# A change to a kernel

A Trainium2 kernel in raw Bass. Each change is traced through the code before it is run; then its result is given, and at the end why.

## The inputs

From the reference program:

~~~python
kernel_name = 'mk_flamingo_gated_d1_seqx_r8_d4f94b'
~~~

The reference program's inputs, by name, type and shape:

~~~text
x: float32 [8, 256, 128]
ctx_1024: float32 [8, 1601, 128]
mask_1x1xSxS2_ik0: int32 [1, 1, 256, 1601]
g_xattn: float32 [1]
g_ffn: float32 [1]
L0_xattn_w_q: float32 [128, 128]
L0_xattn_w_k: float32 [128, 128]
L0_xattn_w_v: float32 [128, 128]
L0_xattn_w_o: float32 [128, 128]
L0_ffn_Wg: float32 [128, 8]
L0_ffn_bg: float32 [8]
L0_ffn_W1: float32 [8, 128, 512]
L0_ffn_W2: float32 [8, 128, 512]
L0_ffn_W3: float32 [8, 512, 128]
~~~

## The kernel

This version passes the check below. Parts that the changes do not touch are left out, as marked.

~~~python
from contextlib import ExitStack
import concourse.bass as bass
from concourse import mybir
F32 = mybir.dt.float32
BF16 = mybir.dt.bfloat16
I32 = mybir.dt.int32
U32 = mybir.dt.uint32
ALU = mybir.AluOpType
ACT = mybir.ActivationFunctionType
AX = mybir.AxisListType
P = 128
B, S, D = 8, 256, 128
H, DK = 16, 8
SK = 1601
QT = S // P
NWIN = 4
TILE = 100
# ... lines 18 to 20 left out
E, HID, CAP = 8, 512, 320
HK = HID // P
T = B * S
# ... lines 24 to 29 stand in the diff
SROWS = MAX_ROW + 3
NSET = 3
KPAD = WKEYS + 1
VCOL = 32
# ... lines 34 to 38 left out
class Chain:
    def __init__(self, eng, sem, per, wait=None):
        self.eng, self.sem, self.per, self.wait = eng, sem, per, wait or (lambda eng, s, value: eng.wait_ge(s, value))
    def at(self, b):
        self.base, self.k = b * self.per, 0
        return self
    def next(self, instruction):
        self.k += 1
        instruction.then_inc(self.sem, 1)
        self.wait(self.eng, self.sem, self.base + self.k)
# ... lines 49 to 53 left out
def flamingo_kernel(nc, x, ctx, mask, g_xattn, g_ffn, w_q, w_k, w_v, w_o, w_g, b_g, w1, w2, w3, out):
    slots = nc.dram_tensor("slots", [E * CAP, ROW], F32, kind="Internal").ap()
    kspread = nc.dram_tensor("kspread", [NSET, P, 6, WKEYS], BF16, kind="Internal").ap()
# ... lines 57 to 60 left out
    with ExitStack() as stack:
        def sb(name, shape, dt):
            return stack.enter_context(nc.sbuf_tensor(name, shape, dt))
        def sem(name):
            return stack.enter_context(nc.semaphore(name))
        ident = sb("ident", [P, P], F32)
        identb = sb("identb", [P, P], BF16)
# ... lines 68 to 93 left out
        qparts = sb("qparts", [P, 3, S], BF16)
        qrest = sb("qrest", [P, S], F32)
# ... lines 96 to 100 left out
        xnT = sb("xnT", [P, S], F32)
        valid = sb("valid", [P, 3, QT], F32)
        KSa = sb("KSa", [P, PAIRS * (SK + 3)], BF16)
        QS = sb("QS", [P, NSET, PAIRS, 2, S], BF16)
        VSf = sb("VSf", [P, NSET, 4, H * VCOL], F32)
# ... lines 106 to 114 stand in the diff
        OCT = sb("OCT", [P, S], F32)
        bn2 = sb("bn2", [P, QT, 6], F32)
        mv2 = sb("mv2", [P, QT, 2], F32)
# ... lines 118 to 120 left out
        xn2T = sb("xn2T", [P, S], F32)
# ... lines 122 to 131 left out
        before = sb("before", [P, 3, E], BF16)
# ... lines 133 to 164 left out
        ps_s = [stack.enter_context(nc.psum_tensor(f"ps_s{i}", [P, 512], F32)) for i in range(2)]
        ps_t = [stack.enter_context(nc.psum_tensor(f"ps_t{i}", [P, 1024], F32)) for i in range(2)]
        ps_o = stack.enter_context(nc.psum_tensor("ps_o", [P, 512], F32))
        ps_m = stack.enter_context(nc.psum_tensor("ps_m", [P, 512], F32))
# ... lines 169 to 192 left out
        s_ctxT = sem("ctxT_copied")
        s_k_ps = sem("k_in_psum")
        s_k_hi = sem("k_high")
        s_k_r = sem("k_rest")
# ... lines 197 to 199 left out
        s_v = sem("v_copied")
# ... lines 201 to 207 left out
        s_q_r = sem("q_rest")
# ... lines 209 to 215 left out
        s_mx = sem("maxima_taken")
        s_mgen = sem("general_max_chain")
        s_mp = sem("max_parts_chain")
        s_mT_ps = sem("mT_in_psum")
        s_mT = sem("mT_copied")
        s_mr = sem("max_rows_written")
        s_st = sem("scores_for_exp")
        s_ex = sem("exp_done")
        s_pv = sem("pv_done")
        s_ot = sem("out_copied")
        s_oq = sem("out_turned")
        s_rsum = sem("sums_inverted")
        s_on = sem("out_normed")
# ... lines 229 to 239 left out
        s_lg = sem("logits_made")
# ... lines 241 to 247 left out
        s_pick = sem("place_picked")
# ... lines 249 to 266 left out
        s_settle = sem("nothing")
        class Path:
# ... lines 269 to 272 left out
            def set_of(self, b):
                return 0 if self.general else b % NSET
# ... lines 275 to 283 left out
        padded, general = Path(False), Path(True)
# ... lines 285 to 287 left out
        def wait(eng, s, value):
            if not isinstance(value, int):
                eng.wait_ge(s, value)
                settle(eng)
            elif value > 0:
                eng.wait_ge(s, value)
# ... lines 294 to 299 left out
        def _(eng):
# ... lines 301 to 320 left out
            def stack_k(path, b, i):
                n = b * path.nw + i
                st = path.set_of(b)
# ... lines 324 to 327 left out
                else:
                    wait(eng, s_ks[st], 32 * (b // NSET))
                for r0, parts in ((0, 3), (3, 2), (5, 1)):
                    eng.dma_start(kspread[st, :, r0:r0 + parts, :], kparts[:, 0:parts, :]).then_inc(s_kd, 16)
                eng.wait_ge(s_kd, 48 * (n + 1))
                if not path.general:
                    wait(eng, s_st, H * (b - NSET + 1))
                dst = path.ks(b, i)
                src = kspread[st].rearrange("(s h d) n k -> h (d n) s k", h=2, d=DK)
                for hp in range(2):
                    eng.dma_start(dst[PROWS * hp:PROWS * (hp + 1), :, :], src[hp])\
                       .then_inc(s_ks[i if path.general else st], 16)
            def stack_q(path, b):
                st = path.set_of(b)
                eng.wait_ge(s_q_lo, b + 1)
                if not path.general:
                    wait(eng, s_qs[st], 32 * (b // NSET))
                for r0, parts, part in ((0, 3, 0), (3, 2, 1), (5, 1, 2)):
                    eng.dma_start(qspread[st, :, r0:r0 + parts, :],
                                  qparts[:, part:part + 1, :].broadcast_to([P, parts, S])).then_inc(s_qd, 16)
                eng.wait_ge(s_qd, 48 * (b + 1))
                if not path.general:
                    wait(eng, s_st, H * (b - NSET + 1))
# ... lines 351 to 362 stand in the diff
            def expert_weights(e):
                eng.dma_start(W1S[:, e, :], w1[e]).then_inc(s_expw, 16)
                eng.dma_start(W2S[:, e, :], w2[e]).then_inc(s_expw, 16)
                eng.dma_start(W3S[:, e, :, :], w3[e].rearrange("(k p) d -> p k d", p=P)).then_inc(s_expw, 16)
            def q_ones():
                eng.dma_start(QS[MASK_ROW:MAX_ROW].rearrange("c t s h q -> c (t s h) q"),
                              ones_row[0:1, 0:S].unsqueeze(1).broadcast_to([1, NSET * H, S])).then_inc(s_const, 16)
# ... lines 370 to 372 left out
            with eng.If(fast == 1):
# ... lines 374 to 378 left out
                every = KSa[:, 0:NSET * PAIRS * KPAD].rearrange("p (s k) -> p s k", k=KPAD)
                eng.dma_start(every[MAX_ROW:SROWS], ones_row[0:3, :].unsqueeze(1).broadcast_to([3, NSET * PAIRS, KPAD]))\
                   .then_inc(s_const, 16)
                q_ones()
                eng.wait_ge(s_kbias, 1)
                eng.dma_start(every[MASK_ROW:MAX_ROW, :, 0:WKEYS],
                              keybias[:, :].unsqueeze(1).broadcast_to([1, NSET * PAIRS, WKEYS])).then_inc(s_const, 16)
# ... lines 386 to 404 stand in the diff
                eng.wait_ge(s_rowpat, 2)
                eng.wait_ge(s_fill, NSET)
                quarters = KSa[:, :].rearrange("p (s k) -> p s k", k=(SK + 3) // 4)
                quarter = (SK + 3) // 4
                eng.dma_start(quarters[MAX_ROW:SROWS], ones_row[0:3, 0:quarter].unsqueeze(1)
                              .broadcast_to([3, 4 * PAIRS, quarter])).then_inc(s_const, 16)
                q_ones()
                eng.dma_start(quarters[MASK_ROW:MAX_ROW], zero_row[:, 0:quarter].unsqueeze(1)
                              .broadcast_to([1, 4 * PAIRS, quarter])).then_inc(s_const, 16)
                with eng.Fori(0, B) as b:
                    load_ctx(general, b, 0)
                    load_ctx(general, b, 1)
                    for i in range(NWIN):
                        stack_k(general, b, i)
# ... lines 419 to 425 stand in the diff
                    expert_weights(e)
            with eng.If(fast == 1):
                eng.wait_ge(s_scat[0], 32 * B)
# ... lines 429 to 440 left out
        def _(eng):
            setup = Chain(eng, s_pre, 11).at(0)
# ... lines 443 to 456 left out
            for st in range(NSET):
                eng.memset(VSf[:, st, :, :], 0.0).then_inc(s_vones, 1)
# ... lines 459 to 463 left out
            mp_chain = Chain(eng, s_mp, 6, wait)
            rs2_chain = Chain(eng, s_rs2, 2, wait)
            rt_chain = Chain(eng, s_rt, 19, wait)
            def rstd_of(b):
# ... lines 468 to 470 left out
                c = rs_chain.at(b)
                c.next(eng.tensor_scalar(vareps[:, :], mv[:, :, 1], EPS, None, ALU.add))
                c.next(eng.tensor_tensor(rstd[:, :], vareps[:, :], halfpow[:, :], ALU.pow))
            def split_k(path, b, i):
                n = b * path.nw + i
                wait(eng, s_k_r, n + 1)
                if i >= 1 or not path.general:
                    wait(eng, s_kd, 48 * n)
                eng.tensor_copy(kparts[:, 1, :], krest[:, :]).then_inc(s_k_mid, 1)
                wait(eng, s_k_mid, n + 1)
                eng.tensor_tensor(kparts[:, 2, :], krest[:, :], kparts[:, 1, :], ALU.subtract).then_inc(s_k_lo, 1)
            def split_q(path, b):
                wait(eng, s_q_r, b + 1)
                if not path.general:
                    wait(eng, s_qd, 48 * b)
# ... lines 486 to 505 stand in the diff
                c = rs2_chain.at(b)
                c.next(eng.tensor_scalar(vareps2[:, :], mv2[:, :, 1], EPS, None, ALU.add))
                c.next(eng.tensor_tensor(rstd2[:, :], vareps2[:, :], halfpow[:, :], ALU.pow))
            def route_labels(b, p):
# ... lines 510 to 513 left out
                eng.tensor_tensor(gap[:, :], top[:, :, 1], top[:, :, 0], ALU.subtract).then_inc(s_gap, 1)
                c = rt_chain.at(b)
# ... lines 516 to 551 left out
            fast = eng.value_load(flag[0:1, 0:1], min_val=0, max_val=1)
            with eng.If(fast == 1):
                for b in range(2):
# ... lines 555 to 566 stand in the diff
                        rstd2_of(b - 1)
# ... lines 568 to 574 stand in the diff
                rstd2_of(B - 1)
                scatter(B - 1, (B - 1) % 2, route_labels(B - 1, (B - 1) % 2))
            with eng.Else():
# ... lines 578 to 581 left out
                    eng.memset(VSg[g].rearrange("p t (h c) -> p (t h) c", c=VCOL)[:, :, DK:DK + 1], 1.0).then_inc(s_vg, 1)
                with eng.Fori(0, B) as b:
                    rstd_of(b)
# ... lines 585 to 591 stand in the diff
            sw_chain = Chain(eng, s_sw, 14)
            for e in range(E):
                eng.wait_ge(s_disp[e], 32)
                c = sw_chain.at(e)
                for n, cs in ((P, slice(0, 2)), (64, slice(2, 3))):
# ... lines 597 to 602 left out
                    c.next(eng.tensor_tensor(wt, first_w, second_w, ALU.subtract))
# ... lines 604 to 616 left out
        def _(eng):
# ... lines 618 to 627 left out
            def copy_ctxT(path, b, i):
                n = b * path.nw + i
                eng.wait_ge(s_ctxT_ps, n + 1)
                if i >= 1 or not path.general:
                    wait(eng, s_v_ps, n)
                eng.activation(ctxT[:, :], ps_m[:, 0:WKEYS], ACT.Copy).then_inc(s_ctxT, 1)
            def high_k(path, b, i):
# ... lines 635 to 638 left out
                eng.activation(kparts[:, 0, :], ps_m[:, 0:WKEYS], ACT.Copy).then_inc(s_k_hi, 1)
            def copy_xnT(b):
                eng.wait_ge(s_xnT_ps, b + 1)
                eng.activation(xnT[:, :], ps_m[:, 0:S], ACT.Copy).then_inc(s_xnT, 1)
            def copy_v(path, b, i):
                n = b * path.nw + i
                eng.wait_ge(s_v_ps, n + 1)
                if path.general:
                    eng.wait_ge(s_vg, 4)
                    g = 4 * i
                    dst = VSg[g // 8][:, g % 8:g % 8 + 4, :]
                else:
                    if b < NSET:
                        eng.wait_ge(s_vones, 2 * NSET)
                    wait(eng, s_pv, 4 * (b - NSET + 1))
                    dst = VSf[:, b % NSET, :, :]
                dst = dst.rearrange("p t (h c) -> p (t h) c", c=VCOL)[0:TILE + 1, :, 0:DK]
                src = ps_m[0:TILE + 1, :].rearrange("p (n c) -> p n c", c=DK)
                eng.activation(dst, src, ACT.Copy).then_inc(s_v, 1)
            def high_q(path, b):
                eng.wait_ge(s_q_ps, b + 1)
# ... lines 660 to 670 stand in the diff
                if r >= 2 or not path.general:
                    wait(eng, s_pv, 4 * path.nw * b + r - 1)
                eng.activation(probs[0:TILE + 1, (4 * r + j) % 8, :], ps_t[(4 * r + j) % 2][0:TILE + 1, :], ACT.Exp,
                               scale=SCALE).then_inc(s_ex, 1)
            def copy_o(path, b, u):
                eng.wait_ge(s_pv, path.nw * (4 * b + u + 1))
                if u >= 1 or not path.general:
                    wait(eng, s_oq, 4 * b + u)
                eng.activation(OT[:, :], ps_o[:, 0:S], ACT.Copy).then_inc(s_ot, 1)
            def copy_oc(b):
                eng.wait_ge(s_oc_ps, b + 1)
                eng.activation(OCT[:, :], ps_m[:, 0:S], ACT.Copy).then_inc(s_oc, 1)
            def copy_xn2T(b):
                eng.wait_ge(s_xn2T_ps, b + 1)
                eng.activation(xn2T[:, :], ps_m[:, 0:S], ACT.Copy).then_inc(s_xn2T, 1)
# ... lines 686 to 692 left out
            with eng.If(fast == 1):
                for b in range(2):
                    copy_ctxT(padded, b, 0)
                    high_k(padded, b, 0)
# ... lines 697 to 712 stand in the diff
                            copy_oc(b - 1)
                        if h == 7 and ahead:
                            copy_xnT(b + 2)
                        if h == 9 and ahead:
                            high_q(padded, b + 2)
# ... lines 718 to 726 stand in the diff
                copy_o(padded, B - 1, 3)
                copy_oc(B - 1)
                copy_xn2T(B - 1)
                exp_gap(B - 1)
            with eng.Else():
                for t in range(0, NT, 4):
                    eng.wait_ge(s_bT_ps, t // 4 + 1)
                    eng.activation(biasT[0:TILE + 1, t:t + 4, :].rearrange("p t q -> p (t q)"),
                                   ps_m[0:TILE + 1, :].bitcast(BF16), ACT.Copy).then_inc(s_bT, 1)
                with eng.Fori(0, B) as b:
                    for i in range(NWIN):
                        copy_ctxT(general, b, i)
                        high_k(general, b, i)
# ... lines 740 to 746 stand in the diff
                                exp(general, b, NWIN * u + i, j)
                        copy_o(general, b, u)
# ... lines 749 to 757 left out
            def weighted_rows(e):
# ... lines 759 to 761 left out
                for k, (_, n) in enumerate(CT):
                    eng.activation(orow[0:n, e % 2, k, :], ps_s[e % 2][0:n, D * k:D * (k + 1)], ACT.Copy,
# ... lines 764 to 771 left out
        def _(eng):
            eng.wait_ge(s_pre, 5)
            eng.wait_ge(s_w, 64)
            for n in range(4):
                ins = eng.transpose(ps_m[:, D * n:D * (n + 1)], wraw[:, n, :], ident[:, :])
            ins.then_inc(s_wT_ps, 1)
# ... lines 778 to 785 left out
            def turn_ctx(path, b, i, free):
                wait(eng, *free)
                if path.general:
                    eng.wait_ge(s_ctx[i % 2], 32 * (2 * b + i // 2 + 1))
                    cb = i % 2
                else:
                    eng.wait_ge(s_ctx[b % 2], 32 * (b // 2 + 1))
                    cb = b % 2
                for t in range(4):
                    n = TILE + (t == 3)
                    ins = eng.transpose(ps_m[:, TILE * t:TILE * t + n], C[0:n, cb, t, :], ident[0:n, 0:n])
                ins.then_inc(s_ctxT_ps, 1)
            def project_k(path, b, i):
                eng.wait_ge(s_ctxT, b * path.nw + i + 1)
                eng.matmul(ps_m[:, 0:WKEYS], wT[:, 1, :], ctxT[:, :], start=True, stop=True).then_inc(s_k_ps, 1)
            def turn_xn(b, free):
                wait(eng, *free)
                eng.wait_ge(s_xn, 2 * (b + 1))
                for q in range(QT):
                    ins = eng.transpose(ps_m[:, P * q:P * (q + 1)], xn[:, q, :], ident[:, :])
                ins.then_inc(s_xnT_ps, 1)
            def project_v(path, b, i, free):
                wait(eng, *free)
                eng.wait_ge(s_ctxT, b * path.nw + i + 1)
                for t in range(4):
                    ins = eng.matmul(ps_m[0:TILE + 1, D * t:D * (t + 1)], ctxT[:, TILE * t:TILE * t + TILE + 1],
                                     wT[:, 2, :], start=True, stop=True)
                ins.then_inc(s_v_ps, 1)
            def project_q(b, free):
                wait(eng, *free)
                eng.wait_ge(s_xnT, b + 1)
                eng.matmul(ps_m[:, 0:S], wT[:, 0, :], xnT[:, :], start=True, stop=True).then_inc(s_q_ps, 1)
            def score_for_max(path, b, k):
                i, h, q = k // (2 * H), k // 2 % H, k % 2
                n = 2 * H * path.nw * b + k
                if k % (2 * H) == 0:
                    if path.general:
                        eng.wait_ge(s_ks[i], 32 * (b + 1))
                    else:
                        eng.wait_ge(s_ks[b % NSET], 32 * (b // NSET + 1))
                if k == 0:
                    if path.general:
                        eng.wait_ge(s_qs[0], 32 * (b + 1))
                    else:
                        eng.wait_ge(s_qs[b % NSET], 32 * (b // NSET + 1))
                    eng.wait_ge(s_const, 48)
                if not path.general:
                    wait(eng, s_mx, n - 1)
                elif k >= 2:
# ... lines 835 to 853 stand in the diff
                for t in range(4):
                    ins = eng.matmul(dst[0:TILE + 1, S * t:S * (t + 1)],
                                     path.ks(b, i)[0:SROWS, h // 2, TILE * t:TILE * t + TILE + 1],
                                     QS[0:SROWS, st, h // 2, h % 2, :], start=True, stop=not path.general)
                    if path.general:
# ... lines 859 to 872 stand in the diff
                        ins = eng.matmul(ps_o[VCOL * j:VCOL * (j + 1), 0:S],
# ... lines 874 to 880 stand in the diff
                for q in range(QT):
                    ins = eng.transpose(ps_m[:, P * q:P * (q + 1)], OT[:, P * q:P * (q + 1)], ident[:, :])
                ins.then_inc(s_oq, 1)
            def turn_normed(b, free):
                wait(eng, *free)
                eng.wait_ge(s_on, 4 * (b + 1))
                for q in range(QT):
                    ins = eng.transpose(ps_m[:, P * q:P * (q + 1)], O[:, q, :, :].rearrange("p h d -> p (h d)"), ident[:, :])
                ins.then_inc(s_oc_ps, 1)
            def project_out(b, free):
                wait(eng, *free)
                eng.wait_ge(s_oc, b + 1)
                for q in range(QT):
                    ins = eng.matmul(ps_m[:, D * q:D * (q + 1)], OCT[:, P * q:P * (q + 1)], wT[:, 3, :], start=True, stop=True)
                ins.then_inc(s_y, 1)
            def turn_xn2(b, p, free):
                wait(eng, *free)
                eng.wait_ge(s_xn2, 2 * (b + 1))
                for q in range(QT):
                    ins = eng.transpose(ps_m[:, P * q:P * (q + 1)], rows[:, p, q, 0:D], ident[:, :])
                ins.then_inc(s_xn2T_ps, 1)
            def make_logits(b, free):
                wait(eng, *free)
                eng.wait_ge(s_xn2T, b + 1)
                for q in range(QT):
                    ins = eng.matmul(ps_m[:, E * q:E * (q + 1)], xn2T[:, P * q:P * (q + 1)], wg[:, :], start=True, stop=True)
                ins.then_inc(s_lg_ps, 1)
            def number_tokens(b, free):
                wait(eng, *free)
                eng.wait_ge(s_rt, 19 * b + 8)
                both = QT * E
                eng.matmul(ps_m[:, 0:both], tri[:, :], label[:, :, :].rearrange("p q e -> p (q e)"), start=True, stop=False)
                eng.matmul(ps_m[:, 0:both], onesb[:, :], before[:, 0:QT, :].rearrange("p q e -> p (q e)"),
# ... lines 914 to 918 left out
            with eng.If(fast == 1):
                for b in range(2):
                    turn_ctx(padded, b, 0, (s_q_r, b))
                    project_k(padded, b, 0)
                    turn_xn(b, (s_k_r, b + 1))
                    project_v(padded, b, 0, (s_xnT, b + 1))
# ... lines 925 to 948 stand in the diff
                            turn_xn(b + 2, (s_oc, b) if b else (s_v, 3))
                        if h == 7 and b >= 1:
                            project_out(b - 1, (s_xnT, b + 3) if ahead else (s_oc, b))
                        if h == 8 and ahead:
                            project_q(b + 2, (s_x2, b))
                        if h == 9:
                            turn_out(b, 0, (s_q_r, b + 3) if ahead else (s_x2, b))
                        if h == 10 and b >= 1:
                            turn_xn2(b - 1, (b - 1) % 2, (s_on, 4 * b + 1))
                        if h == 11:
                            turn_out(b, 1, (s_xn2T, b) if b else (s_on, 1))
# ... lines 960 to 974 stand in the diff
                turn_normed(B - 1, (s_on, 4 * B))
                project_out(B - 1, (s_oc, B))
                turn_xn2(B - 1, (B - 1) % 2, (s_x2, B))
                make_logits(B - 1, (s_xn2T, B))
                number_tokens(B - 1, (s_lg, B))
            with eng.Else():
                eng.wait_ge(s_gb, 4)
                for t in range(NT):
                    if t % 4 == 0 and t:
                        eng.wait_ge(s_bT, t // 4)
                    for q in range(QT):
                        ins = eng.transpose(ps_m[0:TILE + 1, :].bitcast(BF16)[:, S * (t % 4) + P * q:S * (t % 4) + P * (q + 1)],
                                            attend[:, q, TILE * t:TILE * t + TILE + 1], identb[:, :])
                    if t % 4 == 3:
                        ins.then_inc(s_bT_ps, 1)
                eng.wait_ge(s_bT, 4)
                with eng.Fori(0, B) as b:
                    for i in range(NWIN):
                        turn_ctx(general, b, i, (s_v, NWIN * b + i) if i else (s_bT, 4))
                        project_k(general, b, i)
                        project_v(general, b, i, (s_k_r, NWIN * b + i + 1))
                    turn_xn(b, (s_v, NWIN * (b + 1)))
# ... lines 997 to 1009 stand in the diff
                    make_logits(b, (s_xn2T, b + 1))
                    number_tokens(b, (s_lg, b + 1))
                    end_of_batch(eng, b)
            def turn_slots(e):
                if e == 0:
                    eng.wait_ge(s_pick, B)
# ... lines 1016 to 1018 left out
                for k, (c0, n) in enumerate(CT):
                    ins = eng.transpose(ps_m[:, c0:c0 + n], disp[0:n, e, k, 0:D], ident[0:n, 0:n])
                ins.then_inc(s_dT_ps, 1)
            def hidden(e, k):
# ... lines 1023 to 1027 left out
                for g, w in enumerate((W1S, W2S)):
                    ins = eng.matmul(ps_t[n % 2][:, 512 * g:512 * g + CAP], w[:, e, P * k:P * (k + 1)],
                                     dispT[:, e % 2, :], start=True, stop=True)
                ins.then_inc(s_h_ps, 1)
            def expert_out(e):
                eng.wait_ge(s_h, HK * (e + 1))
                wait(eng, s_orow, 3 * (e - 1))
                for c, (c0, n) in enumerate(CT):
                    for k in range(HK):
                        ins = eng.matmul(ps_s[e % 2][0:n, D * c:D * (c + 1)], hT[e % 2][:, k, c0:c0 + n], W3S[:, e, k, :],
                                         start=(k == 0), stop=(k == HK - 1))
                ins.then_inc(s_o_ps, 1)
# ... lines 1040 to 1049 left out
        def _(eng):
# ... lines 1051 to 1053 left out
            for st in range(NSET):
                eng.memset(QS[:, st].rearrange("p s h q -> p (s h q)").bitcast(U32), 0).then_inc(s_fill, 1)
            eng.wait_ge(s_wT_ps, 1)
            eng.tensor_copy(wT[:, 0:3, :], ps_m[:, 0:3 * D].rearrange("p (n d) -> p n d", n=3)).then_inc(s_wT, 1)
            eng.wait_ge(s_tanh, 1)
            eng.tensor_scalar(wT[:, 3, :], ps_m[:, 3 * D:4 * D], tanhs[:, 0:1], None, ALU.mult).then_inc(s_wT, 1)
# ... lines 1060 to 1076 left out
            eng.tensor_scalar(keybias[:, :], colsum[:, 1, :], -FAR / S, None, ALU.mult).then_inc(s_kbias, 1)
# ... lines 1078 to 1080 left out
            gmax = Chain(eng, s_mgen, 4 * H * NWIN + 1, wait)
# ... lines 1082 to 1112 left out
            def rest_q(path, b):
# ... lines 1114 to 1116 left out
                eng.tensor_tensor(qrest[:, :], ps_m[:, 0:S], qparts[:, 0, :], ALU.subtract).then_inc(s_q_r, 1)
            def maximum(b, k):
                if k == 0:
                    wait(eng, s_mp, 6 * (b - 1))
                wait(eng, s_sc, 2 * H * b + k + 1)
                eng.tensor_reduce(wmax[:, b % 2, k % 2, k // 2:k // 2 + 1], ps_s[k % 2][:, 0:WKEYS], AX.X, ALU.max)\
                   .then_inc(s_mx, 1)
            def general_maxima(b):
                c = gmax.at(b)
                for k in range(2 * H * NWIN):
                    i, h, q = k // (2 * H), k // 2 % H, k % 2
                    wait(eng, s_sc, 2 * H * NWIN * b + k + 1)
# ... lines 1129 to 1133 left out
            def norm_out(path, b, u, between=None):
                wait(eng, s_oq, 4 * b + u + 1)
                if u >= 1 or not path.general:
                    wait(eng, s_on, 4 * b + u)
                if u == 0 and not path.general:
                    wait(eng, s_oc_ps, b)
                turned = ps_m[:, 0:S].rearrange("p (q j c) -> p q j c", q=QT, c=VCOL)
                eng.reciprocal(rsum[:, :, :], turned[:, :, :, DK]).then_inc(s_rsum, 1)
                if between:
                    maximum(*between)
                wait(eng, s_rsum, 4 * b + u + 1)
                for q in range(QT):
                    ins = eng.tensor_tensor(O[:, q, 4 * u:4 * u + 4, :], turned[:, q, :, 0:DK],
                                            rsum[:, q, :].unsqueeze(2).broadcast_to([P, 4, DK]), ALU.mult)
                    if q == QT - 1:
                        ins.then_inc(s_on, 1)
            def add_out(b):
                wait(eng, s_y, b + 1)
                xb = x_pair(b)
                eng.tensor_tensor(xb, ps_m[:, 0:S].rearrange("p (q d) -> p q d", q=QT), xb, ALU.add).then_inc(s_x2, 1)
# ... lines 1154 to 1166 left out
            def normalise2(b, p):
# ... lines 1168 to 1171 left out
                for q in range(QT):
                    eng.tensor_scalar(rows[:, p, q, 0:D], xb[:, q, :], mv2[:, q, 0:1], rstd2[:, q:q + 1],
                                      ALU.subtract, ALU.mult).then_inc(s_xn2, 1)
            def top_two(b):
# ... lines 1176 to 1178 left out
                eng.tensor_tensor(logits[:, :, :], ps_m[:, 0:QT * E].rearrange("p (q e) -> p q e", q=QT), bg[:, :, :], ALU.add)\
                   .then_inc(s_lg, 1)
                wait(eng, s_lg, b + 1)
# ... lines 1182 to 1189 left out
            def pick_places(b):
                wait(eng, s_seq, b + 1)
                for q in range(QT):
                    ins = eng.tensor_tensor(picked[:, q, :, :], ps_m[:, E * q:E * (q + 1)].unsqueeze(1).broadcast_to([P, 2, E]),
                                            hot[:, q, :, :], ALU.mult)
                    ins.then_inc(s_pickq, 1) if q == 0 else ins.then_inc(s_pick, 1)
                wait(eng, s_pickq, b + 1)
                wait(eng, s_pick, b + 1)
# ... lines 1198 to 1200 left out
            with eng.If(fast == 1):
# ... lines 1202 to 1204 left out
                    rest_k(padded, b, 0)
                    normalise(padded, b)
                    rest_q(padded, b)
# ... lines 1208 to 1221 stand in the diff
                        if h == 8 and b >= 1:
                            moments2_end(b - 1)
                        if h == 9 and ahead:
# ... lines 1225 to 1252 stand in the diff
                norm_out(padded, B - 1, 3)
                add_out(B - 1)
                moments2(B - 1)
# ... lines 1256 to 1260 left out
            with eng.Else():
                gb = Chain(eng, s_gb, 4).at(0)
# ... lines 1263 to 1265 left out
                for q in range(QT):
                    ins = eng.tensor_scalar(attend[:, q, :], attend[:, q, :], -1.0, valid[:, 2, q:q + 1], ALU.add, ALU.mult)
                    if q == 0:
                        ins.then_inc(s_gbq, 1)
                gb.next(ins)
# ... lines 1271 to 1291 left out
            def copy_slots(e):
                eng.wait_ge(s_dT_ps, e + 1)
                wait(eng, s_h_ps, HK * (e - 1))
                eng.tensor_copy(dispT[:, e % 2, :], ps_m[:, 0:CAP]).then_inc(s_dT, 1)
# ... lines 1296 to 1324 left out
~~~

## The check

Each version is built for the chip and then run in the instruction-level simulator with its race detector on. The run must end, and the outputs must be finite and agree with the reference within bounds. A version can fail by a data race, a semaphore race, a deadlock, NaN or inf, wrong values, a read of memory that it has not written, or a refusal by the build. The simulator fills memory that was never written with NaN and refuses most reads of bytes that still belong to an earlier tile.

## Change 1, to the kernel above

~~~diff
--- before.py
+++ after.py
@@ -24,6 +24,7 @@
 NTT = T // P
 ROW = D + 4
 PAIRS = H // 2
+HH = H // 2
 PROWS = 6 * DK
 MASK_ROW = 2 * PROWS
 MAX_ROW = MASK_ROW + 1
@@ -106,9 +107,9 @@
         probs = sb("probs", [P, 8, 4 * S], F32)
         wmax = sb("wmax", [P, NWIN, QT, H], F32)
         rowmax = sb("rowmax", [P, QT, H], F32)
-        mrest = sb("mrest", [P, 2, QT, H], F32)
-        mparts = sb("mparts", [P, QT, 3, H], BF16)
-        mT = sb("mT", [3 * H, S], BF16)
+        mrest = sb("mrest", [P, 2, QT, HH], F32)
+        mparts = sb("mparts", [P, 2, QT, 3, HH], BF16)
+        mT = sb("mT", [3 * HH, 2, S], BF16)
         OT = sb("OT", [P, S], F32)
         rsum = sb("rsum", [P, QT, 4], F32)
         O = sb("O", [P, QT, H, DK], F32)
@@ -351,12 +352,13 @@
                 src = qspread[st].rearrange("(s h d) n k -> h (d n) s k", h=2, d=DK)
                 for hp in range(2):
                     eng.dma_start(QS[PROWS * hp:PROWS * (hp + 1), st, :, hp, :], src[hp]).then_inc(s_qs[st], 16)
-            def max_rows(path, b):
-                st = path.set_of(b)
-                eng.wait_ge(s_mT, b + 1)
+            def max_rows(path, b, half):
+                st, s0 = path.set_of(b), half * PAIRS // 2
+                eng.wait_ge(s_mT, 2 * b + half + 1)
                 for c in range(3):
-                    eng.dma_start(QS[MAX_ROW + c:MAX_ROW + c + 1, st, :, :, :].rearrange("c s h q -> c (s h) q"),
-                                  mT[H * c:H * (c + 1), :]).then_inc(s_mr, 16)
+                    dst = QS[MAX_ROW + c:MAX_ROW + c + 1, st, s0:s0 + PAIRS // 2, :, :]
+                    eng.dma_start(dst.rearrange("c s h q -> c (s h) q"), mT[HH * c:HH * (c + 1), half, :])\
+                       .then_inc(s_mr, 16)
             def store_x2(b):
                 eng.wait_ge(s_x2, b + 1)
                 eng.dma_start(out_tiles[:, b], x_pair(b)).then_inc(s_x2out, 16)
@@ -386,19 +388,20 @@
                 for b in range(2):
                     stack_k(padded, b, 0)
                     stack_q(padded, b)
-                max_rows(padded, 0)
                 load_ctx(padded, 2, 0)
+                max_rows(padded, 0, 0)
                 for b in range(B):
-                    expert_weights(b)
                     if b + 3 < B:
                         load_ctx(padded, b + 3, 0)
+                    max_rows(padded, b, 1)
+                    expert_weights(b)
                     if b + 2 < B:
                         stack_k(padded, b + 2, 0)
                         stack_q(padded, b + 2)
                     if b >= 1:
                         store_x2(b - 1)
                     if b + 1 < B:
-                        max_rows(padded, b + 1)
+                        max_rows(padded, b + 1, 0)
                 store_x2(B - 1)
             with eng.Else():
                 load_x()
@@ -419,7 +422,8 @@
                         if i + 2 < NWIN:
                             load_ctx(general, b, i + 2)
                     stack_q(general, b)
-                    max_rows(general, b)
+                    for half in range(2):
+                        max_rows(general, b, half)
                     store_x2(b)
                     end_of_batch(eng, b)
                 for e in range(E):
@@ -486,20 +490,20 @@
                 eng.tensor_copy(qparts[:, 1, :], qrest[:, :]).then_inc(s_q_mid, 1)
                 wait(eng, s_q_mid, b + 1)
                 eng.tensor_tensor(qparts[:, 2, :], qrest[:, :], qparts[:, 1, :], ALU.subtract).then_inc(s_q_lo, 1)
-            def max_parts(path, b):
+            def max_parts(path, b, half):
                 if path.general:
                     wait(eng, s_mgen, (2 * 2 * H * NWIN + 1) * (b + 1))
                 else:
-                    eng.wait_ge(s_mx, 2 * H * (b + 1))
-                    wait(eng, s_mT_ps, b)
-                c = mp_chain.at(b)
-                src = rowmax[:, :, :] if path.general else wmax[:, b % 2, :, :]
+                    eng.wait_ge(s_mx, 2 * H * b + 2 * HH * (half + 1))
+                    wait(eng, s_mT_ps, 2 * b + half - 1)
+                c = mp_chain.at(2 * b + half)
+                src = (rowmax[:, :, :] if path.general else wmax[:, b % 2, :, :])[:, :, HH * half:HH * (half + 1)]
                 c.next(eng.tensor_scalar(mrest[:, 0], src, -1.0, None, ALU.mult))
-                c.next(eng.tensor_copy(mparts[:, :, 0, :], mrest[:, 0]))
-                c.next(eng.tensor_tensor(mrest[:, 1], mrest[:, 0], mparts[:, :, 0, :], ALU.subtract))
-                c.next(eng.tensor_copy(mparts[:, :, 1, :], mrest[:, 1]))
-                c.next(eng.tensor_tensor(mrest[:, 0], mrest[:, 1], mparts[:, :, 1, :], ALU.subtract))
-                c.next(eng.tensor_copy(mparts[:, :, 2, :], mrest[:, 0]))
+                c.next(eng.tensor_copy(mparts[:, half, :, 0, :], mrest[:, 0]))
+                c.next(eng.tensor_tensor(mrest[:, 1], mrest[:, 0], mparts[:, half, :, 0, :], ALU.subtract))
+                c.next(eng.tensor_copy(mparts[:, half, :, 1, :], mrest[:, 1]))
+                c.next(eng.tensor_tensor(mrest[:, 0], mrest[:, 1], mparts[:, half, :, 1, :], ALU.subtract))
+                c.next(eng.tensor_copy(mparts[:, half, :, 2, :], mrest[:, 0]))
                 c.end()
             def rstd2_of(b):
                 wait(eng, s_ln2, 4 * (b + 1))
@@ -555,12 +559,13 @@
                     rstd_of(b)
                     split_k(padded, b, 0)
                     split_q(padded, b)
-                max_parts(padded, 0)
+                max_parts(padded, 0, 0)
                 c = None
                 for b in range(B):
+                    max_parts(padded, b, 1)
                     if b + 2 < B:
+                        split_k(padded, b + 2, 0)
                         rstd_of(b + 2)
-                        split_k(padded, b + 2, 0)
                     if b >= 2:
                         scatter(b - 2, b % 2, c)
                     if b >= 1:
@@ -568,7 +573,7 @@
                     if b + 2 < B:
                         split_q(padded, b + 2)
                     if b + 1 < B:
-                        max_parts(padded, b + 1)
+                        max_parts(padded, b + 1, 0)
                     if b >= 1:
                         c = route_labels(b - 1, (b - 1) % 2)
                 scatter(B - 2, B % 2, c)
@@ -585,7 +590,8 @@
                     for i in range(NWIN):
                         split_k(general, b, i)
                     split_q(general, b)
-                    max_parts(general, b)
+                    for half in range(2):
+                        max_parts(general, b, half)
                     rstd2_of(b)
                     scatter(b, 0, route_labels(b, 0))
                     end_of_batch(eng, b)
@@ -660,11 +666,11 @@
                 if not path.general:
                     wait(eng, s_qd, 48 * b)
                 eng.activation(qparts[:, 0, :], ps_m[:, 0:S], ACT.Copy).then_inc(s_q_hi, 1)
-            def copy_mT(path, b):
-                eng.wait_ge(s_mT_ps, b + 1)
+            def copy_mT(path, b, half):
+                eng.wait_ge(s_mT_ps, 2 * b + half + 1)
                 if not path.general:
-                    wait(eng, s_mr, 48 * b)
-                eng.activation(mT[:, :], ps_m[0:3 * H, 0:S // 2].bitcast(BF16), ACT.Copy).then_inc(s_mT, 1)
+                    wait(eng, s_mr, 48 * (2 * b + half - 1))
+                eng.activation(mT[:, half, :], ps_m[0:3 * HH, 0:S // 2].bitcast(BF16), ACT.Copy).then_inc(s_mT, 1)
             def exp(path, b, r, j):
                 n = 16 * path.nw * b + 4 * r + j
                 eng.wait_ge(s_st, n + 1)
@@ -697,16 +703,17 @@
                     copy_xnT(b)
                     copy_v(padded, b, 0)
                     high_q(padded, b)
-                copy_mT(padded, 0)
+                copy_mT(padded, 0, 0)
+                copy_ctxT(padded, 2, 0)
                 for b in range(B):
                     ahead = b + 2 < B
                     for h in range(H):
                         if h == 1 and ahead:
-                            copy_ctxT(padded, b + 2, 0)
-                        if h == 2 and ahead:
                             high_k(padded, b + 2, 0)
                         if h == 2 and b >= 1:
                             copy_o(padded, b - 1, 3)
+                        if h == 3:
+                            copy_mT(padded, b, 1)
                         if h == 5 and ahead:
                             copy_v(padded, b + 2, 0)
                         if h == 6 and b >= 1:
@@ -718,9 +725,11 @@
                         if h == 11 and b >= 1:
                             copy_xn2T(b - 1)
                         if h == 14 and b + 1 < B:
-                            copy_mT(padded, b + 1)
+                            copy_mT(padded, b + 1, 0)
                         if h in (6, 10, 14):
                             copy_o(padded, b, h // 4 - 1)
+                        if h == 15 and b + 3 < B:
+                            copy_ctxT(padded, b + 3, 0)
                         exp(padded, b, h // 4, h % 4)
                     if b >= 1:
                         exp_gap(b - 1)
@@ -740,7 +749,8 @@
                         copy_v(general, b, i)
                     copy_xnT(b)
                     high_q(general, b)
-                    copy_mT(general, b)
+                    for half in range(2):
+                        copy_mT(general, b, half)
                     for u in range(4):
                         for i in range(NWIN):
                             for j in range(4):
@@ -835,19 +845,23 @@
                     eng.wait_ge(s_mgen, 257 * b + 2 * (k - 2) + 1)
                 eng.matmul(ps_s[k % 2][:, 0:WKEYS], QS[0:MAX_ROW, path.set_of(b), h // 2, h % 2, P * q:P * (q + 1)],
                            path.ks(b, i)[0:MAX_ROW, h // 2, :], start=True, stop=True).then_inc(s_sc, 1)
-            def turn_max(b, free):
+            def turn_max(b, half, free):
                 wait(eng, *free)
-                wait(eng, s_mp, 6 * (b + 1))
-                dst = ps_m[0:3 * H, 0:S // 2].bitcast(BF16)
-                for q in range(QT):
-                    ins = eng.transpose(dst[:, P * q:P * (q + 1)], mparts[:, q, :, :].rearrange("p c h -> p (c h)"), identb[:, :])
+                wait(eng, s_mp, 6 * (2 * b + half + 1))
+                dst = ps_m[0:3 * HH, 0:S // 2].bitcast(BF16)
+                for q in range(QT):
+                    ins = eng.transpose(dst[:, P * q:P * (q + 1)], mparts[:, half, q, :, :].rearrange("p c h -> p (c h)"),
+                                        identb[:, :])
                 ins.then_inc(s_mT_ps, 1)
             def score_for_exp(path, b, r, j):
                 u, i = r // path.nw, r % path.nw
                 h, k = 4 * u + j, 4 * r + j
                 n = 16 * path.nw * b + k
-                if k == 0:
-                    eng.wait_ge(s_mr, 48 * (b + 1))
+                if path.general:
+                    if k == 0:
+                        eng.wait_ge(s_mr, 96 * (b + 1))
+                elif h % HH == 0:
+                    eng.wait_ge(s_mr, 96 * b + 48 * (h // HH + 1))
                 if k >= 2 or not path.general:
                     wait(eng, s_ex, n - 1)
                 dst, st = ps_t[k % 2], path.set_of(b)
@@ -859,14 +873,15 @@
                         ins = eng.matmul(dst[0:TILE + 1, S * t:S * (t + 1)], identb[0:TILE + 1, 0:TILE + 1],
                                          biasT[0:TILE + 1, 4 * i + t, :], start=False, stop=True)
                 ins.then_inc(s_st, 1)
-            def weigh_v(path, b, r):
+            def weigh_v(path, b, r, tiles=range(4)):
                 u, i = r // path.nw, r % path.nw
-                eng.wait_ge(s_ex, path.nw * 16 * b + 4 * r + 4)
-                if u == 0 and i == 0:
-                    eng.wait_ge(s_v, path.nw * (b + 1))
-                if i == 0 and (u >= 1 or not path.general):
-                    wait(eng, s_ot, 4 * b + u)
-                for t in range(4):
+                if 0 in tiles:
+                    eng.wait_ge(s_ex, path.nw * 16 * b + 4 * r + 4)
+                    if u == 0 and i == 0:
+                        eng.wait_ge(s_v, path.nw * (b + 1))
+                    if i == 0 and (u >= 1 or not path.general):
+                        wait(eng, s_ot, 4 * b + u)
+                for t in tiles:
                     d = path.depth(i, t)
                     for j in range(4):
                         h = 4 * u + j
@@ -874,7 +889,8 @@
                                          path.vs(b, i, t)[0:d, VCOL * h:VCOL * (h + 1)],
                                          probs[0:d, (4 * r + j) % 8, S * t:S * (t + 1)],
                                          start=(i == 0 and t == 0), stop=(i == path.nw - 1 and t == 3))
-                ins.then_inc(s_pv, 1)
+                if 3 in tiles:
+                    ins.then_inc(s_pv, 1)
             def turn_out(b, u, free):
                 wait(eng, *free)
                 eng.wait_ge(s_ot, 4 * b + u + 1)
@@ -925,24 +941,25 @@
                     project_q(b, (s_v, b + 1))
                 for k in range(2 * H):
                     score_for_max(padded, 0, k)
-                turn_max(0, (s_q_r, 2))
+                    if k == 3 * H // 2:
+                        turn_max(0, 0, (s_q_r, 2))
+                turn_ctx(padded, 2, 0, (s_mT, 1))
                 for b in range(B):
-                    left = list(range(2 * H)) if b + 1 < B else []
                     ahead = b + 2 < B
                     for h in range(H):
                         score_for_exp(padded, b, h // 4, h % 4)
-                        for k in left[3 * h:3 * h + 1]:
-                            score_for_max(padded, b + 1, k)
+                        if b + 1 < B:
+                            score_for_max(padded, b + 1, 2 * h)
                         if h == 0 and ahead:
-                            turn_ctx(padded, b + 2, 0, (s_on, 4 * b - 1) if b else (s_mT, 1))
-                        if h == 1 and ahead:
                             project_k(padded, b + 2, 0)
-                        if h == 2 and b >= 2:
+                        if h == 1 and b >= 2:
                             number_tokens(b - 2, (s_k_r, b + 3) if ahead else (s_on, 4 * b - 1))
+                        if h == 2:
+                            turn_max(b, 1, (s_pick, b - 1) if b >= 2 else (s_k_r, b + 3))
                         if h == 3 and b >= 1:
-                            turn_out(b - 1, 3, (s_pick, b - 1) if b >= 2 else (s_k_r, b + 3))
+                            turn_out(b - 1, 3, (s_mT, 2 * b + 2))
                         if h == 4 and ahead:
-                            project_v(padded, b + 2, 0, (s_on, 4 * b) if b else (s_k_r, 3))
+                            project_v(padded, b + 2, 0, (s_on, 4 * b) if b else (s_mT, 2))
                         if h == 5 and b >= 1:
                             turn_normed(b - 1, (s_v, b + 3) if ahead else (s_on, 4 * b))
                         if h == 6 and ahead:
@@ -960,15 +977,19 @@
                         if h == 12 and b >= 1:
                             make_logits(b - 1, (s_on, 4 * b + 2))
                         if h == 13 and b + 1 < B:
-                            turn_max(b + 1, (s_lg, b) if b else (s_on, 2))
+                            turn_max(b + 1, 0, (s_lg, b) if b else (s_on, 2))
+                        if h == 14 and b + 3 < B:
+                            turn_ctx(padded, b + 3, 0, (s_mT, 2 * b + 3))
                         if h == 15:
-                            turn_out(b, 2, (s_mT, b + 2) if b + 1 < B else (s_lg, b))
-                        if h % 4 == 1 and h >= 5:
-                            weigh_v(padded, b, h // 4 - 1)
-                        if h == 1 and b >= 1:
-                            weigh_v(padded, b - 1, 3)
-                        for k in left[3 * h + 1:3 * h + 3]:
-                            score_for_max(padded, b + 1, k)
+                            turn_out(b, 2, (s_ctxT, b + 4) if b + 3 < B else (s_mT, 2 * b + 3) if b + 1 < B else (s_lg, b))
+                        group = (b, h // 4 - 1) if h >= 5 else (b - 1, 3)
+                        weigh = h % 4 == 1 and group[0] >= 0
+                        if weigh:
+                            weigh_v(padded, *group, tiles=range(2))
+                        if b + 1 < B:
+                            score_for_max(padded, b + 1, 2 * h + 1)
+                        if weigh:
+                            weigh_v(padded, *group, tiles=range(2, 4))
                 weigh_v(padded, B - 1, 3)
                 number_tokens(B - 2, (s_on, 4 * B - 1))
                 turn_out(B - 1, 3, (s_pick, B - 1))
@@ -997,13 +1018,14 @@
                     project_q(b, (s_xnT, b + 1))
                     for k in range(2 * H * NWIN):
                         score_for_max(general, b, k)
-                    turn_max(b, (s_q_r, b + 1))
+                    for half in range(2):
+                        turn_max(b, half, (s_mT, 2 * b + 1) if half else (s_q_r, b + 1))
                     for u in range(4):
                         for i in range(NWIN):
                             for j in range(4):
                                 score_for_exp(general, b, NWIN * u + i, j)
                             weigh_v(general, b, NWIN * u + i)
-                        turn_out(b, u, (s_on, 4 * b + u) if u else (s_mT, b + 1))
+                        turn_out(b, u, (s_on, 4 * b + u) if u else (s_mT, 2 * b + 2))
                     turn_normed(b, (s_on, 4 * b + 4))
                     project_out(b, (s_oc, b + 1))
                     turn_xn2(b, 0, (s_x2, b + 1))
@@ -1208,14 +1230,12 @@
                 for k in range(2 * H):
                     maximum(0, k)
                 for b in range(B):
-                    left = list(range(2 * H)) if b + 1 < B else []
                     ahead = b + 2 < B
                     for h in range(H):
                         if h == 0 and ahead:
                             moments(b + 2)
-                        if h == 2 and ahead:
+                        if h == 1 and ahead:
                             rest_k(padded, b + 2, 0)
-                        if h == 1 and ahead:
                             moments_end(b + 2)
                         if h == 4 and ahead:
                             normalise(padded, b + 2)
@@ -1225,28 +1245,21 @@
                             rest_q(padded, b + 2)
                         if h == 10 and b >= 1:
                             normalise2(b - 1, (b - 1) % 2)
-                        for k in left[3 * h:3 * h + 1]:
-                            maximum(b + 1, k)
-                        rest = left[3 * h + 1:3 * h + 3]
-                        between = (b + 1, rest[0]) if rest and (h == 9 or (h == 3 and b >= 1)) else None
-                        if h == 2 and b >= 2:
+                        if b + 1 < B:
+                            maximum(b + 1, 2 * h)
+                        then = (b + 1, 2 * h + 1) if b + 1 < B else None
+                        norms = {3: (b - 1, 3), 9: (b, 0), 11: (b, 1), 15: (b, 2)}.get(h, (-1, 0))
+                        if h == 1 and b >= 2:
                             pick_places(b - 2)
-                        if h == 3 and b >= 1:
-                            norm_out(padded, b - 1, 3, between)
                         if h == 7 and b >= 1:
                             add_out(b - 1)
                             moments2(b - 1)
-                        if h == 9:
-                            norm_out(padded, b, 0, between)
-                        rest = rest[1:] if between else rest
-                        if h == 11:
-                            norm_out(padded, b, 1)
                         if h == 12 and b >= 1:
                             top_two(b - 1)
-                        if h == 15:
-                            norm_out(padded, b, 2)
-                        for k in rest:
-                            maximum(b + 1, k)
+                        if norms[0] >= 0:
+                            norm_out(padded, *norms, between=then)
+                        elif then:
+                            maximum(*then)
                     if b >= 1:
                         invert_den(b - 1)
                 pick_places(B - 2)
~~~

### Trace

1. Hunks in order.
- Constants: `HH = 8`. `mrest` holds half the heads, `mparts` is split by half, and `mT` becomes `[24, 2, S]`.
- Sync: `max_rows` writes half the heads per call, counting 48 on `s_mr`. `load_ctx(2)` moves ahead of the first `max_rows`; the loop order changes. The general path calls both halves.
- Pool-side block: `max_parts` takes a half, with `mp_chain.at(2 * b + half)`. `split_k` now precedes `rstd_of`.
- Scalar: `copy_mT` takes a half. `copy_ctxT(2)` moves before the loop and `copy_ctxT(b + 3)` to h 15; `high_k` moves to h 1.
- PE: `turn_max` by half, new `s_mr` waits, `weigh_v` in two parts, scores for the next batch at two per head. `turn_ctx(b + 3)` goes to h 14, leaving `project_k(b + 2)` alone at h 0; the `ps_m` free tokens are rewritten.
- Vector: two `maximum` calls per head; the second sits inside `norm_out` at h 3, 9, 11 and 15.

2. Shapes. `mparts[:, half, q, :, :]` flattens to 3·8 = 24 columns, so each transpose fills 24 partitions by 128 bf16. `dst = ps_m[0:3 * HH, 0:S // 2].bitcast(BF16)` holds 256 of them. `mT[HH * c:HH * (c + 1), half, :]` is 8 rows of 256. The destination is 4 pairs × 2 × 256 from `s0 = 4 * half`, head = 2·pair + h. Sizes and head order agree.

3. Does `max_parts` reuse its buffers safely? Half m = 2b+half waits `s_mT_ps >= m - 1`. The previous user of `mparts[:, half]` is m−2, whose turn raises that count to m−1. It closes there. The input wait is 32b+16(half+1): 16 for (0,0), 32 for (0,1), 256 for (7,1). These match two maxima per head.

4. `maximum` still has `wait(eng, s_mp, 6 * (b - 1))`, though a batch now raises `s_mp` by 12. Does batch b overwrite `wmax[:, b % 2]` too early? Both halves of batch b−2 need 12(b−1), so this wait alone is too weak. But PE runs `turn_max(b - 2, 1)` at h 2 of iteration b−2, waiting `s_mp >= 12(b−1)`. `score_for_max(b, 0)` follows on PE in iteration b−1, and `maximum` waits `s_sc` for it. The order is carried through PE.

5. `s_mr` now counts two DMA groups per batch. Can `copy_mT`'s wait for 48(m−1) be met by group m−1 in place of m−2? `copy_mT(b, 1)` stands at h 3, after `exp(b, 0..2)`. Those need `score_for_exp(b, 0)`, which saw 96b+48, so group 2b had landed. `copy_mT(b + 1, 0)` at h 14 follows `exp(b, 13)`, hence the h 8 score, which saw 96b+96. Each group therefore lands before the next copy lets another start. Mixed increments do not arise.

6. Startup, for deadlock. PE issues scores 0..24, then `turn_max(0, 0)` needs `s_mp` 6, which needs `s_mx` 16; 25 scores suffice. Scalar's `copy_mT(0, 0)` gives `s_mT` 1, and `turn_ctx(2)` then needs `load_ctx(2)`, issued before `max_rows(0, 0)`. That function's buffer wait is in left-out lines. At iteration 0, `project_k(2)` leads to `high_k` and `rest_k` at h 1, giving `s_k_r` 3 for `turn_max(0, 1)` at h 2. Its `s_mp` 12 needs `s_mx` 32, and PE finishes those 32 scores before the loop. No cycle appears in the printed lines.

7. `weigh_v` in two parts: the waits go with tile 0 and `s_pv` rises after tile 3. The score matmul between writes `ps_s`, while the group accumulates in `ps_o`. Start is only at i 0, t 0. The accumulation is undisturbed.

8. Now the single bank `ps_m` across the loop's back edge. At iteration 0: h 13 `turn_max(1, 0)`; h 14 `turn_ctx(3, (s_mT, 3))`; h 15 `turn_out(0, 2, (s_ctxT, 4))`. `copy_ctxT(3)` is the fourth copy, so `s_ctxT` 4 means the context has been read. Likewise `s_mT` 3 is `copy_mT(1, 0)`. Both tokens are right.

9. The next writer is `project_k(padded, 3, 0)` at h 0 of iteration 1. It has no `free` argument; its only wait is `eng.wait_ge(s_ctxT, b * path.nw + i + 1)`, that is 4, already observed before `turn_out(0, 2)`. In `ps_m[:, 0:256]` stands the turned output, which vector's `norm_out(0, 2)` must read through `eng.reciprocal(rsum...)` and two multiplies, ending at `s_on` 3. The removed line held exactly that token: `turn_ctx(padded, b + 2, 0, (s_on, 4 * b - 1) if b else (s_mT, 1))`, value 3 at b 1. Does another PE wait replace it?

10. PE's instructions between the two are these.
- `score_for_max(1, 31)` at h 15 waits `s_mx >= 62`.
- `score_for_exp(1, 0)` waits `s_mr` 144 and `s_ex` 15. The first comes from `copy_mT(1, 0)`, before the turn; the second is `exp(0, 14)`.
- `score_for_max(2, 0)` waits the key and query stacks of batch 2, `s_const`, and `s_mx >= 63`.

Vector at h 15 runs `maximum(1, 30)`, raising `s_mx` to 63, and only then `norm_out(0, 2, between=(1, 31))`. So 63 is reached before the reciprocal. Even count 64 would come before the multiplies. Batch 2's stacks are issued in sync's iteration 0 and their conditions involve no `s_on` 3.

11. Does `s_oq` order the other direction? It says the turn is finished before the reads; it does not hold PE back. Scalar's `exp(0, 15)` does not read `s_on` either. Issue order within PE says nothing about vector's reads. The write by `project_k(3)` and the reads by `norm_out(0, 2)` are unordered on the same bytes, bank and partitions. The Trainium skill's PSUM page says a TensorE write together with a VectorE read of one bank and quadrant is a collision that hardware does not arbitrate. The same pair repeats for b 2 to 5.

12. Remaining tokens: `number_tokens(b - 2)` at h 1 waits `s_k_r` b+3, `turn_max(b, 1)` waits `s_pick` b−1, `turn_out(b - 1, 3)` waits `s_mT` 2b+2, and `project_v` waits `s_on` 4b. Each names the reader just before it. For b 6 and 7, `number_tokens` carries `s_on` 4b−1, so the token is missing only where `project_k` comes first.

13. General path: `turn_max(b, 1)` waits `s_mT` 2b+1, and `turn_out(b, 0)` waits 2b+2; `s_mr` 96(b+1) covers both groups. Nothing wrong is printed there. Whether the inputs take the padded branch is in left-out lines; the work reorganised here is that branch.

14. Weighing: the one fault found is the lost `s_on` 4b−1 guard on `ps_m` before `project_k` in padded iterations 1 to 5. It is an ordering hole on every schedule, whether or not values are damaged. The forecast is a data race reported between `project_k(3)` and `norm_out(0, 2)`.

Verdict before the run: it fails with a data race (chance of passing: 6 in 100).

### Result

The version failed with a data race.

~~~text
PsumBankConflict: PSUM bank conflict (core 0): DVE READ(ps_m) and the earlier PE WRITE(ps_m) both use PSUM bank 7, partitions 0-31, and nothing orders them: the earlier instruction is PE instruction #246 and engine DVE is only synchronized with PE instructions through #239.
Prior Instruction I-3799 :  PE Matmult wait:S[ctxT_copied]>=4 out=[dt.float32@ps_m_set:[[512, 128], [1, 401]]] in=[dt.float32@ctxT_set:[[401, 128], [1, 401]], dt.float32@wT_set+128:[[512, 128], [1, 128]]] start_tensor_calc=True stop_tensor_calc=True tile_size=(128, 128) tile_position=(0, 0)  update:S[k_in_psum]++1
Current Instruction I-7988 : DVE Reciprocal wait:S[out_normed]>=2 out=[dt.float32@rsum_set:[[8, 128], [1, 8]]] in=[dt.float32@ps_m_set+8:[[512, 128], [32, 8]]]  update:S[sums_inverted]++1
~~~

## Trying a fix

Steps 9 to 11 found it: the PE Matmult waiting `ctxT_copied` 4 is `project_k(padded, 3, 0)`, and the DVE Reciprocal waiting `out_normed` 2 is `norm_out(0, 2)`. A repair can restore the `s_on` 4b−1 wait ahead of that matmul; the other printed `ps_m` handoffs keep their tokens.

~~~diff
--- before.py
+++ after.py
@@ -952,4 +952,5 @@
                             score_for_max(padded, b + 1, 2 * h)
                         if h == 0 and ahead:
+                            wait(eng, s_on, 4 * b - 1)
                             project_k(padded, b + 2, 0)
                         if h == 1 and b >= 2:
~~~

For b 1 to 5 the wait counts `norm_out(b - 1, 2)`; at b 0 the value is negative and `wait` skips it. No cycle is likely: that norm's inputs, `turn_out(b - 1, 2)` and score 31, are issued by PE before the wait. The remaining risk is a later fault in left-out lines, such as a buffer reuse in `moments_end` or `scatter` after the reordering, which the early stop hid. The printed handoffs and counts otherwise agree. Chance of passing: 88 in 100.

The patched version passed the check.

The run passed, on the simulator only (the patched version was not run on a chip), so the deadlock and later faults that the forecast allowed for did not appear. The patch cures the fault: PE, with `project_k` and what follows it, waits at h 0 for the end of `norm_out(b - 1, 2)`, where the moved `turn_ctx` waited for it before the change, and the reordering stays. Outside the fault, `6 * (b - 1)` in `maximum` is out of date by step 4's count; the order through PE covers it.

## Why change 1 failed

The rule comes from the Trainium skill's PSUM page: accesses by two engines to one bank and quadrant must be ordered. Before the change `project_k` had no wait for the norm of its own; the `turn_ctx` in front of it at h 0 carried `(s_on, 4 * b - 1) if b`. On a chip the PSUM page gives a hardware collision or wrong reads where the two accesses overlap in time, and a late read would see overwritten values.

The trace in hindsight. The forecast of a data race was right, and steps 9 to 11 decided it. Step 10's claim about batch 2's stacks rests partly on left-out lines; the message supports it, since it finds no order for this pair. Step 6 leaves the buffer wait of `load_ctx` open; the patched version ran to its end, so no deadlock shows in the simulator. The repeats at b 2 to 5 were not run to a message; the patched version covers them with the same expression.

To carry over. When a change moves the writer that carried a shared PSUM bank's release wait, find which instruction now writes that bank next after each earlier write, across the loop's back edge too, and check that it is ordered after the other engine's last access to the same quadrants of the bank, by a wait of its own or through other waits.
